# A change to a kernel

A Trainium2 kernel in raw Bass. Each change is traced through the code before it is run; then its result is given, and at the end why.

## The inputs

From the reference program:

~~~python
kernel_name = 'mk_cond_seq_d1_seqx_r2_5cddd0'
~~~

The reference program's inputs, by name, type and shape:

~~~text
x: float32 [64, 128, 512]
cond_1024: float32 [64, 512]
L0_cond_norm1_w: float32 [512]
L0_cond_film1_w: float32 [512, 1024]
L0_cond_film1_b: float32 [1024]
L0_cond_q_w: float32 [512, 512]
L0_cond_q_b: float32 [512]
L0_cond_k_w: float32 [512, 512]
L0_cond_k_b: float32 [512]
L0_cond_v_w: float32 [512, 512]
L0_cond_v_b: float32 [512]
L0_cond_proj_w: float32 [512, 512]
L0_cond_proj_b: float32 [512]
L0_cond_norm2_w: float32 [512]
L0_cond_film2_w: float32 [512, 1024]
L0_cond_film2_b: float32 [1024]
L0_cond_mlp_w1: float32 [512, 2048]
L0_cond_mlp_b1: float32 [2048]
L0_cond_mlp_w2: float32 [2048, 512]
L0_cond_mlp_b2: float32 [512]
~~~

## The kernel

This version passes the check below. Parts that the changes do not touch are left out, as marked.

~~~python
from contextlib import ExitStack
import concourse.bass as bass
from concourse import mybir
F32 = mybir.dt.float32
F32R = mybir.dt.float32r
ACT = mybir.ActivationFunctionType
ALU = mybir.AluOpType
AX_X = mybir.AxisListType.X
P = 128
EPS = 1e-6
GB = 4
TOK = GB * P
PAIR = 2 * TOK
KD = 4
D = KD * P
WARM_UP = 10
SBUF_BASE = 16512
RING = 8
WOUT = 8
SLOTS = 56
UP_ORDER = ("P1", "P6", "P7", "P5", "P2", "P4", "P3")
DOWN_ORDER = ("P1", "P5", "P6", "P7", "P2", "P4", "P3")
SPLIT_ORDER = ("P6", "P7", "P4", "P1", "P5", "P2", "P3")
PREP_ORDER = ("P1", "P2", "P4", "P5", "P6", "P7", "P3")
BANK = {"P1": 0, "P2": 0, "P6": 1, "P7": 2, "P4": 2, "P5": 3, "P3": 3}
FRESH = ("P1", "P6", "P7", "P5")
def column_map(KH):
    at, out = 0, {}
    for name, n in (("n1", KD), ("f1b", 2 * KD), ("bq", KD), ("bk", KD), ("bv", KD), ("bp", KD),
                    ("n2", KD), ("f2b", 2 * KD), ("b2", KD), ("b1", KH)):
        out[name] = (at, at + n)
        at += n
    return out
def split3(hi_a, lo_a, hi_b, lo_b):
    return ((hi_a, hi_b), (lo_a, hi_b), (hi_a, lo_b))
def tokens(b):
    return slice(b * P, (b + 1) * P)
def by_batch(a):
    return a.rearrange("p (b t) -> p b t", t=P)
def wait_used(engine, sem, uses):
    if uses > 0:
        engine.wait_ge(sem, uses)
def stream(p, phase, i):
    return 2 * SLOTS * p + SLOTS * phase + i
def cond_block_kernel(nc, x, xT, cols, bias_rows, condT, wqT, wkT, wq, wk, wvT, wp, wpT, f1w, f2w, w1, w2,
                      outT, x2T, wu, wd, rs, rs2):
    B, N, _ = x.shape
    H = w1.shape[1]
    KH = H // P
    HALF = KH // 2
    GROUPS = B // GB
    PAIRS = GROUPS // 2
    SCALE = float(D) ** -0.5
    ROOT_D = float(D) ** 0.5
    assert N == P and x.shape[2] == D and KH == 16 and GROUPS == 16
    LAST = GROUPS - 1
    CHUNKS = 2 * HALF // 2
# ... lines 58 to 66 left out
    with ExitStack() as ctx:
        def at(kb, name, shape, dt=F32):
            return nc.alloc_sbuf_tensor_at(name, shape, dt, offset=SBUF_BASE + int(kb * 1024))
        def sem(name):
            return ctx.enter_context(nc.semaphore(name))
        def sems(name, n):
            return [sem(f"{name}{i}") for i in range(n)]
        ring = [at(2 * r, f"ring{r}", [P, 2, 2, P], F32R) for r in range(RING)]
        x11, x12, x21, x22 = (at(16 + 16 * i, n, [P, HALF, TOK]) for i, n in enumerate(("x11", "x12", "x21", "x22")))
        stage_hi = [at(80 + 8 * r, f"stage_hi{r}", [P, 2, TOK], F32R) for r in range(2)]
        stage_lo = [at(84 + 8 * r, f"stage_lo{r}", [P, 2, TOK], F32R) for r in range(2)]
        sq_mlp = at(80, "sq_mlp", [P, KD, PAIR])
        sq_hi_mlp, sq_lo_mlp = at(84, "sq_hi_mlp", [P, PAIR], F32R), at(88, "sq_lo_mlp", [P, PAIR], F32R)
        hn = at(96, "hn", [P, KD, PAIR])
        op_at = {"P6": 112, "P4": 120, "P7": 128, "P1": 136, "P5": 144, "P2": 152, "P3": 160}
        op_hi = {q: at(kb, "op_hi_" + q, [P, 2, TOK], F32R) for q, kb in op_at.items()}
        op_lo = {q: at(kb + 4, "op_lo_" + q, [P, 2, TOK], F32R) for q, kb in op_at.items()}
        xres = at(168, "xres", [P, KD, PAIR])
        tmix_mlp = [at(168 + 4 * i, f"tmix{i}", [P, 2, TOK]) for i in range(3)]
# ... lines 86 to 90 left out
        def keep(name, shape, dt=F32):
            size = 4
            for n in shape[1:]:
                size *= n
            t = at(perm_at[0], name, shape, dt)
            perm_at[0] += -(-size // 32) * 32 / 1024
            return t
        film1, film2 = keep("film1", [P, 2 * KD, B]), keep("film2", [P, 2 * KD, B])
        vecs = keep("vecs", [P, cols.shape[1]])
        ident, ones_r = keep("ident", [P, P]), keep("ones_r", [P, P], F32R)
# ... lines 101 to 110 left out
                                      for i, n in enumerate(("qk_hi", "qk_lo", "vp_hi", "vp_lo")))
        h = [at(152, "h0", [P, KD, TOK]), at(48, "h1", [P, KD, TOK])]
        h_hi = [at(136, "h_hi0", [P, KD, TOK], F32R), at(56, "h_hi1", [P, KD, TOK], F32R)]
        h_lo = [at(144, "h_lo0", [P, KD, TOK], F32R), at(64, "h_lo1", [P, KD, TOK], F32R)]
        g, v = at(72, "g", [P, KD, TOK]), at(80, "v", [P, GB, D])
        probs, pT_sb = at(88, "probs", [P, GB, P]), at(90, "pT_sb", [P, TOK])
        key_bias, key_lo = at(92, "key_bias", [P, TOK]), at(92, "key_lo", [P, TOK], F32R)
        key_hi = at(94, "key_hi", [P, TOK], F32R)
        xT_in = [at(kb, f"xT_in{r}", [P, KD, TOK]) for r, kb in enumerate((168, 128, 176))]
        x_tok = at(160, "x_tok", [P, GB, D])
        norm1_row = [at(184 + 2 * r, f"norm1_row{r}", [P, TOK]) for r in range(2)]
        w1_src, w2_src = at(96, "w1_src", [P, KD, 2, 2 * P]), at(96, "w2_src", [P, 2, 2, D])
        w_sum = {q: at(104 + 2 * i, "w_sum" + q, [P, 2, 2, P]) for i, q in enumerate(("P5", "P6", "P7", "P3"))}
        w_out = [at(kb, f"w_out{r}", [P, 2, 2, 2, P], F32R)
                 for r, kb in enumerate((112, 116, 120, 124, 0, 4, 8, 12))]
        sq_attn = at(112, "sq_attn", [P, KD, PAIR])
        sq_hi_attn, sq_lo_attn = at(116, "sq_hi_attn", [P, PAIR], F32R), at(120, "sq_lo_attn", [P, PAIR], F32R)
        tmix_attn = [at(4 * i, f"tmix_attn{i}", [P, 2, TOK]) for i in range(3)]
        f1w_sb, f2w_sb = (at(0, n, [P, KD, 2 * D]) for n in ("f1w_sb", "f2w_sb"))
        wqT_sb, wkT_sb = at(96, "wqT_sb", [P, KD, D]), at(104, "wkT_sb", [P, KD, D])
        wq_hi, wq_lo, wk_hi, wk_lo = (at(112 + 8 * i, n, [P, KD, D], F32R)
                                      for i, n in enumerate(("wq_hi", "wq_lo", "wk_hi", "wk_lo")))
        wvT_sb, wp_sb = at(48, "wvT_sb", [P, KD, D]), at(56, "wp_sb", [P, KD, D])
# ... lines 134 to 138 left out
        psum = ctx.enter_context(nc.psum_tensor("psum", [P, 8, D], F32))
        ps = [psum[:, i, :] for i in range(8)]
        gv = [ps[2 * j] for j in range(KD)]
        score, pT, out_ps = ps[1], ps[3], (ps[5], ps[7])
# ... lines 143 to 145 left out
        def bank(q, s):
            return ps[2 * BANK[q] + s]
        def banks(q):
            return psum[:, 2 * BANK[q]:2 * BANK[q] + 2, :]
        sums_attn = (ps[3], ps[7])
        sums_mlp = (ps[1], ps[3])
        def col(name):
            return vecs[:, cmap[name][0]:cmap[name][1]]
        b11, b12 = hn[:, 0:2, 0:TOK], hn[:, 0:2, TOK:PAIR]
        b21, b22 = hn[:, 2:4, 0:TOK], hn[:, 2:4, TOK:PAIR]
        def tmix(m):
            return tmix_attn if m == 0 else tmix_mlp
        def op_source(m, q):
            t2, t3, t4 = tmix(m)
            return {"P1": b11, "P2": b21, "P3": b22, "P5": b12, "P6": t2[:], "P7": t3[:], "P4": t4[:]}[q]
        OPERANDS_AT = (0, 1, 6, 12, 13, 14, 22)
        down_source = {"P1": x11, "P5": x12, "P6": x12, "P7": x11, "P2": x21, "P4": x12, "P3": x22}
        def weight_blocks(c):
            if c < CHUNKS // 2:
                def view(k, r):
                    return w1_src[:, k:k + 2, r, :].rearrange("p t (j c) -> p j t c", c=P)
                return view(0, 0), view(2, 0), view(0, 1), view(2, 1)
            def view(r, d):
                return w2_src[:, :, r, d:d + 2 * P].rearrange("p j (t c) -> p j t c", c=P)
            return view(0, 0), view(1, 0), view(0, 2 * P), view(1, 2 * P)
        def x2_halves(n):
            return 32 * (n // 3 + 1)
# ... lines 173 to 189 left out
        x_scaled, h_done_dve, h_done_act, h_hi_done, h_lo_done, key_done = (
            sem(n) for n in ("x_scaled", "h_done_dve", "h_done_act", "h_hi_done", "h_lo_done", "key_done"))
        key_hi_done, key_lo_done, key_row_full, key_col_done, key_scaled_done, top_added = (
            sem(n) for n in ("key_hi_done", "key_lo_done", "key_row_full", "key_col_done", "key_scaled_done", "top_added"))
# ... lines 194 to 200 left out
        sq_done, sq_added, sq_hi_done, sq_lo_done, stat_full, stat_read, stat_loaded = (
            sem(n) for n in ("sq_done", "sq_added", "sq_hi_done", "sq_lo_done", "stat_full", "stat_read", "stat_loaded"))
        eps2_done, rstd2_done, rstd2_stored, row2_loaded = (
            sem(n) for n in ("eps2_done", "rstd2_done", "rstd2_stored", "row2_loaded"))
        hn_scaled, mod_dve, mod_act, mixed, op_hi_done, op_lo_done = (
            sem(n) for n in ("hn_scaled", "mod_dve", "mod_act", "mixed", "op_hi_done", "op_lo_done"))
# ... lines 207 to 216 left out
        def up_slot(p, jj, q):
            return stream(p, 0, 7 * jj + UP_ORDER.index(q)) + 1
        def down_slot(p, q):
            return stream(p, 1, HALF * DOWN_ORDER.index(q) + HALF - 1) + 1
# ... lines 221 to 223 left out
            def load_x_tok(m):
                wait_used(sp, summed, GB * m)
                sp.dma_start(x_tok[:], x_groups[m]).then_inc(x_tok_loaded, 16)
            def load_xT(m):
                sp.dma_start(xT_in[m % 3][:], xT_chunks[:, :, TOK * m:TOK * m + TOK]).then_inc(xT_loaded[m % 3], 16)
            def store_x2(m, half):
                sp.wait_ge(out_read, GB * m + 2 * half + 2)
                sp.dma_start(x2T_chunks[:, 2 * half:2 * half + 2, TOK * m:TOK * m + TOK],
                             xT_in[m % 3][:, 2 * half:2 * half + 2, :]).then_inc(x2_stored[m % 3], 16)
            def norm1_to_row(m):
                sp.wait_ge(rstd_done, m + 1)
                sp.dma_start(rs[m].rearrange("(p j) -> p j", p=P), rstd[:]).then_inc(rstd_stored, 16)
            def load_norm1_row(m):
                sp.wait_ge(rstd_stored, 16 * m + 16)
                sp.dma_start(norm1_row[m % 2][:], rs[m:m + 1, :].broadcast_to([P, TOK])).then_inc(row_loaded[m % 2], 16)
            def load_w_src(c):
                if c == 0:
                    sp.wait_ge(vp_full, KD)
                wait_used(sp, w_split, 7 * c)
                for r in range(2):
                    if c < CHUNKS // 2:
                        sp.dma_start(w1_src[:, :, r, :],
                                     w1_chunks[:, :, r, 2 * P * c:2 * P * c + 2 * P]).then_inc(w_src_loaded, 16)
                    else:
                        j = 2 * c - CHUNKS
                        sp.dma_start(w2_src[:, :, r, :], w2_chunks[:, j:j + 2, r, :]).then_inc(w_src_loaded, 16)
# ... lines 250 to 260 left out
            def load_hn_part(m, k):
                sp.dma_start(hn[:, k, :], x2T_chunks[:, k, PAIR * m:PAIR * m + PAIR]).then_inc(hn_loaded[k], 16)
            def hn_free(m, operands=7):
                if m == 0:
                    for r in range(WOUT):
                        sp.wait_ge(w_stored[r], 16 * (7 * CHUNKS // WOUT))
                else:
                    sp.wait_ge(op_lo_done, 7 * (m - 1) + operands)
                for n in (2 * m, 2 * m + 1):
                    sp.wait_ge(x2_stored[n % 3], x2_halves(n))
            def load_hn(m):
                hn_free(m)
                for k in range(KD):
                    load_hn_part(m, k)
            def spread_sums(m):
                sp.wait_ge(stat_read, 2 * m + 2)
                sp.dma_start(sumsq2[:], norm2_row[0:1, :].rearrange("o (p j) -> o p j", p=P)).then_inc(stat_loaded, 16)
            def norm2_to_row(m):
                sp.wait_ge(rstd2_done, m + 1)
                sp.dma_start(rs2[m].rearrange("(p j) -> p j", p=P), rstd2[:]).then_inc(rstd2_stored, 16)
            def load_norm2_row(m):
                sp.wait_ge(rstd2_stored, 16 * m + 16)
                sp.dma_start(norm2_row[:], rs2[m:m + 1, :].broadcast_to([P, PAIR])).then_inc(row2_loaded, 16)
            def load_slot(w):
                i = w % SLOTS
                if w == 0:
                    sp.wait_ge(op_lo_done, 3)
                if w >= RING:
                    sp.wait_ge(slot_done, w - RING + 1)
                src = wu if (w // SLOTS) % 2 == 0 else wd
                sp.dma_start(ring[w % RING][:].bitcast(F32).rearrange("p t h c -> p (t h c)"),
                             src[i]).then_inc(slot_loaded[w % RING], 16)
            def load_by_rows(w_sb, bias_sb, w, bias, loaded_sem):
                sp.dma_start(w_sb[:], w.rearrange("(k p) n -> p k n", p=P)).then_inc(loaded_sem, 16)
                sp.dma_start(bias_sb[:], bias_rows[bias:bias + 1, :].broadcast_to([P, D])).then_inc(loaded_sem, 16)
# ... lines 296 to 358 left out
            def store_out(p, rows, half, ready, count):
                sp.wait_ge(ready, count)
                t = PAIR * p + TOK * half
                sp.dma_start(outT_chunks[:, 2 * rows:2 * rows + 2, t:t + TOK],
                             xres[:, 2 * rows:2 * rows + 2, TOK * half:TOK * half + TOK]).then_inc(stored, 16)
# ... lines 364 to 415 left out
            def norm1(m):
                pool.wait_ge(summed, GB * m + GB)
                wait_used(pool, rstd_stored, 16 * m)
                nc.gpsimd.tensor_tensor(rstd[:], sumsq[:], eps_sum[:].broadcast_to([P, GB]),
                                        ALU.add).then_inc(eps_added, 1)
                pool.wait_ge(eps_added, m + 1)
                nc.gpsimd.tensor_tensor(rstd[:], rstd[:], minus_half[:].broadcast_to([P, GB]),
                                        ALU.pow).then_inc(rstd_done, 1)
            def norm2(m):
                pool.wait_ge(stat_loaded, 16 * m + 16)
                wait_used(pool, rstd2_stored, 16 * m)
                nc.gpsimd.tensor_tensor(rstd2[:], sumsq2[:], eps_sum[:].broadcast_to([P, 2 * GB]),
                                        ALU.add).then_inc(eps2_done, 1)
                pool.wait_ge(eps2_done, m + 1)
                nc.gpsimd.tensor_tensor(rstd2[:], rstd2[:], minus_half[:].broadcast_to([P, 2 * GB]),
                                        ALU.pow).then_inc(rstd2_done, 1)
            def sum_weights(c):
                a11, a12, a21, a22 = weight_blocks(c)
                s1, s2, s3, s4 = (w_sum[q][:] for q in ("P5", "P6", "P7", "P3"))
                pool.wait_ge(w_src_loaded, 32 * c + 32)
                nc.gpsimd.tensor_tensor(s1, a21, a22, ALU.add).then_inc(w_mixed, 1)
                nc.gpsimd.tensor_tensor(s3, a11, a21, ALU.subtract).then_inc(w_mixed, 1)
                pool.wait_ge(w_mixed, 4 * c + 1)
                nc.gpsimd.tensor_tensor(s2, s1, a11, ALU.subtract).then_inc(w_mixed, 1)
                pool.wait_ge(w_mixed, 4 * c + 3)
                nc.gpsimd.tensor_tensor(s4, a12, s2, ALU.subtract).then_inc(w_mixed, 1)
# ... lines 442 to 475 left out
        def _(pe):
            def product(bank_ap, steps, full):
                for t, (a, b) in enumerate(steps):
                    mm = pe.matmul(bank_ap, a, b, start=t == 0, stop=t == len(steps) - 1)
                if full is not None:
                    mm.then_inc(full, 1)
            def film_product(f, w, j):
                product(film_ps[f][:, j, :], [(w[:, k, tokens(j)], condT_sb[:, k, :]) for k in range(KD)],
                        film_full if j == 2 * KD - 1 else None)
            def weight_product(w, k, into, full, a_hi, a_lo, b_hi, b_lo):
                pe.wait_ge(weights_hi, 2 * (KD * w + k) + 2)
                pe.wait_ge(weights_lo, 2 * (KD * w + k) + 2)
                for c in range(KD):
                    for t, (a, b) in enumerate(split3(a_hi[:, k, tokens(c)], a_lo[:, k, tokens(c)],
                                                      b_hi[:, k, :], b_lo[:, k, :])):
                        mm = pe.matmul(into[c], a, b, start=k == 0 and t == 0, stop=k == KD - 1 and t == 2)
                    if k == KD - 1:
                        mm.then_inc(full, 1)
# ... lines 494 to 510 left out
            def v_product(n, b):
                p = n % 2
                pe.wait_ge(g_read, GB * n + b + 1)
                product(gv[b], [t for k in range(KD) for t in split3(
                    h_hi[p][:, k, tokens(b)], h_lo[p][:, k, tokens(b)], vp_hi[:, k, :], vp_lo[:, k, :])], v_full)
            def key_row(n):
                pe.wait_ge(key_hi_done, n + 1)
                pe.wait_ge(key_lo_done, n + 1)
                wait_used(pe, pT_read, n)
                product(pT, [(ones_r[:], key_hi[:]), (ones_r[:], key_lo[:])], key_row_full)
            def scores(n):
                pe.wait_ge(g_read, GB * n + GB)
                wait_used(pe, exp_done, GB * n)
                for b in range(GB):
                    product(score_b[:, b, :],
                            [(g[:, k, tokens(b)], h[n % 2][:, k, tokens(b)]) for k in range(KD)],
                            scored if b == GB - 1 else None)
            def transpose_probs(n):
                pe.wait_ge(probs_scaled, n + 1)
                wait_used(pe, pT_read, n)
                for b in range(GB):
                    mm = pe.transpose(pT[:, tokens(b)], probs[:, b, :], ident[:])
                mm.then_inc(pT_full, 1)
            def output(n, d):
                if d == 0:
                    pe.wait_ge(pT_read, n + 1)
                    pe.wait_ge(v_read, GB * n + GB)
                wait_used(pe, out_read, GB * n + d - 1)
                for b in range(GB):
                    mm = pe.matmul(out_ps[d % 2][:, tokens(b)], v[:, b, tokens(d)], pT_sb[:, tokens(b)],
                                   start=True, stop=True)
                mm.then_inc(out_full, 1)
            def sum_features(m, hi, lo, into):
                pe.wait_ge(sq_hi_done, m + 1)
                pe.wait_ge(sq_lo_done, m + 1)
                for f in range(2):
                    t = slice(TOK * f, TOK * f + TOK)
                    product(into[f], [(ones_r[:], hi[:, t]), (ones_r[:], lo[:, t])], stat_full if f == 1 else None)
            def up(p, jj, q):
                s, w = jj % 2, stream(p, 0, 7 * jj + UP_ORDER.index(q))
                if jj == 0:
                    pe.wait_ge(op_lo_done, 7 * p + SPLIT_ORDER.index(q) + 1)
                if q in FRESH:
                    if jj < 2 and p > 0:
                        pe.wait_ge({"P1": down_c11, "P6": down_u2, "P7": down_c21, "P5": down_c12}[q], p)
                    elif jj >= 2:
                        pe.wait_ge({"P1": gelu11, "P6": up_u2, "P7": up_c21, "P5": up_c12}[q], HALF * p + jj - 1)
                    if q == "P1" and jj == 3 and p < PAIRS - 1:
                        pe.wait_ge(stat_read, 2 * p + 4)
                else:
                    pe.wait_ge({"P2": up_p1_copied, "P4": up_v, "P3": up_c22}[q], HALF * p + jj + 1)
                pe.wait_ge(slot_loaded[w % RING], 16 * (w // RING + 1))
                a, to = ring[w % RING], bank(q, s)
                steps = [t for kt in range(2) for t in split3(a[:, kt, 0, :], a[:, kt, 1, :],
                                                              op_hi[q][:, kt, :], op_lo[q][:, kt, :])]
                for t, (wt, b) in enumerate(steps):
                    mm = pe.matmul(to, wt, b, start=q in FRESH and t == 0, stop=t == len(steps) - 1,
                                   skip_group_check=True)
                mm.then_inc(slot_done, 1)
            def down(p, q, ss):
                i = DOWN_ORDER.index(q)
                st = 28 * p + 4 * i + ss
                w = stream(p, 1, HALF * i + 2 * ss)
                r = st % 2
                if ss == 0:
                    if q in FRESH:
                        pe.wait_ge({"P1": gelu11, "P5": up_c12, "P6": up_u2, "P7": up_c21}[q], HALF * p + HALF)
                    else:
                        pe.wait_ge({"P2": down_p1_copied, "P4": down_v, "P3": down_c22}[q], p + 1)
                pe.wait_ge(hi_done, st + 1)
                for e in range(2):
                    pe.wait_ge(slot_loaded[(w + e) % RING], 16 * ((w + e) // RING + 1))
                    a = ring[(w + e) % RING]
                    for dt in range(2):
                        for part in range(2):
                            mm = pe.matmul(bank(q, dt), a[:, dt, part, :], stage_hi[r][:, e, :],
                                           start=q in FRESH and ss == 0 and e == 0 and part == 0, stop=False,
                                           skip_group_check=True)
                mm.then_inc(hi_used, 1)
                pe.wait_ge(lo_done, st + 1)
                for e in range(2):
                    a = ring[(w + e) % RING]
                    for dt in range(2):
                        mm = pe.matmul(bank(q, dt), a[:, dt, 0, :], stage_lo[r][:, e, :], start=False,
                                       stop=ss == 3 and e == 1, skip_group_check=True)
                    mm.then_inc(slot_done, 1)
# ... lines 597 to 614 left out
            for n in range(GROUPS):
# ... lines 616 to 621 left out
                v_product(n, 0)
                scores(n)
                v_product(n, 1)
                if n == 11:
                    pe.wait_ge(out_read, GB * n)
                    pe.wait_ge(bias_done, n + 1)
                    sum_features(0, sq_hi_attn, sq_lo_attn, sums_attn)
                v_product(n, 2)
                if n == 10:
                    pe.wait_ge(loaded["f2w"], 16)
                    pe.wait_ge(out_read, GB * n)
                    for j in range(2 * KD):
                        film_product(1, f2w_sb, j)
# ... lines 635 to 653 left out
            for p in range(PAIRS):
                for jj in range(HALF):
                    for q in UP_ORDER:
                        if p == 0 and jj == 0 and q in ("P1", "P6"):
                            continue
                        if p == 0 and jj == 1 and q in ("P5", "P7"):
                            pe.wait_ge(out_read, GB * GROUPS - (q == "P7"))
                        up(p, jj, q)
                        if q == "P6" and jj == 2 and p < PAIRS - 1:
                            pe.wait_ge(gelu11, HALF * p + 2)
                            pe.wait_ge(up_u2, HALF * p + 2)
                            sum_features(p + 1, sq_hi_mlp, sq_lo_mlp, sums_mlp)
                for q in DOWN_ORDER:
                    for ss in range(4):
                        down(p, q, ss)
        @block.scalar
        def _(act):
            def sum_squares(m):
                act.wait_ge(x_tok_loaded, 16 * m + 16)
                wait_used(act, rstd_done, m)
                for b in range(GB):
                    nc.scalar.activation(x_tok[:, b, :], x_tok[:, b, :], ACT.Square,
                                         accum_out=sumsq[:, b:b + 1]).then_inc(summed, 1)
            def modulate(m, k):
                act.wait_ge(x_scaled, KD * m + k + 1)
                for b in range(GB):
                    at_b = h[m % 2][:, k, tokens(b)]
                    c = GB * m + b
                    last = nc.scalar.activation(at_b, at_b, ACT.Identity, bias=film1[:, KD + k, c:c + 1],
                                                scale=film1[:, k, c:c + 1])
                last.then_inc(h_done_act, 1)
            def h_high(m, k):
                if k < 2:
                    act.wait_ge(h_done_dve, 2 * m + k + 1)
                else:
                    act.wait_ge(h_done_act, 2 * m + k - 1)
                nc.scalar.copy(h_hi[m % 2][:, k, :], h[m % 2][:, k, :]).then_inc(h_hi_done, 1)
            def key_high(n):
                act.wait_ge(key_done, KD * n + KD)
                wait_used(act, key_row_full, n)
                nc.scalar.copy(key_hi[:], key_bias[:]).then_inc(key_hi_done, 1)
            def keep_g(n, j):
                act.wait_ge(g_full, GB * n + j + 1)
                nc.scalar.activation(g[:, j, :], gv[j], ACT.Identity, bias=wk_bq[:, j:j + 1]).then_inc(g_read, 1)
            def keep_v(n, b):
                act.wait_ge(v_full, GB * n + b + 1)
                nc.scalar.copy(v[:, b, :], gv[b]).then_inc(v_read, 1)
            def qk_high(c):
                act.wait_ge(prod_full, c + 1)
                nc.scalar.copy(qk_hi[:, c, :], gv[c]).then_inc(prod_hi, 1)
            def vp_high(c):
                act.wait_ge(vp_full, c + 1)
                nc.scalar.copy(vp_hi[:, c, :], vp_ps[c]).then_inc(vp_hi_done, 1)
            def squares_of_pair(m, into, ks=range(KD)):
                for k in ks:
                    act.wait_ge(hn_loaded[k], 16 * m + 16)
                    nc.scalar.activation(into[:, k, :], hn[:, k, :], ACT.Square).then_inc(sq_done, 1)
            def sums_high(m, squares, hi):
                act.wait_ge(sq_added, 3 * m + 3)
                nc.scalar.copy(hi[:], squares[:, 0, :]).then_inc(sq_hi_done, 1)
            def keep_sums(m, source):
                act.wait_ge(stat_full, m + 1)
                wait_used(act, hn_scaled, KD * m)
                for f in range(2):
                    nc.scalar.copy(norm2_row[0:1, TOK * f:TOK * f + TOK], source[f][0:1, :]).then_inc(stat_read, 1)
            def modulate_pair(m, k):
                act.wait_ge(hn_scaled, KD * m + k + 1)
                for b in range(2 * GB):
                    at_b, c = hn[:, k, tokens(b)], 2 * GB * m + b
                    last = nc.scalar.activation(at_b, at_b, ACT.Identity, bias=film2[:, KD + k, c:c + 1],
                                                scale=film2[:, k, c:c + 1])
                last.then_inc(mod_act, 1)
            def operand_high(m, q):
                act.wait_ge(mixed, 4 * m + {"P6": 2, "P7": 3}.get(q, 4))
                nc.scalar.copy(op_hi[q][:], op_source(m, q)).then_inc(op_hi_done, 1)
            def gelu(sem_done, into, jj, source, tile):
                nc.scalar.activation(into[:, jj, :], source, ACT.Gelu,
                                     bias=col("b1")[:, tile:tile + 1]).then_inc(sem_done, 1)
            def gelu_12(p, jj):
                act.wait_ge(up_c12, HALF * p + jj + 1)
                gelu(gelu12, x12, jj, x12[:, jj, :], jj)
            def stage_high(st):
                p, i, ss = st // 28, st % 28 // 4, st % 4
                q = DOWN_ORDER[i]
                if st >= 2:
                    act.wait_ge(hi_used, st - 1)
                    act.wait_ge(lo_done, st - 1)
                ready, count = {"P1": (gelu11, 2), "P5": (x_t1, 2), "P6": (x_t2, 1), "P7": (x_t3, 1), "P2": (gelu21, 2),
                                "P4": (x_t4, 1), "P3": (gelu22, 2)}[q]
                act.wait_ge(ready, count * (4 * p + ss + 1))
                nc.scalar.copy(stage_hi[st % 2][:], down_source[q][:, 2 * ss:2 * ss + 2, :]).then_inc(hi_done, 1)
            for k in range(KD):
                if k == 2:
                    sum_squares(0)
                act.wait_ge(qk_loaded[k], 32)
                for hi, src in ((wq_hi, wqT_sb), (wk_hi, wkT_sb)):
                    nc.scalar.copy(hi[:, k, :], src[:, k, :]).then_inc(weights_hi, 1)
            for k in range(KD):
                act.wait_ge(vp_loaded[k], 32)
                for hi, src in ((wv_hi, wvT_sb), (wp_hi, wp_sb)):
                    nc.scalar.copy(hi[:, k, :], src[:, k, :]).then_inc(weights_hi, 1)
            for c in range(KD):
                qk_high(c)
# ... lines 757 to 768 left out
            for n in range(GROUPS):
# ... lines 770 to 807 left out
                act.wait_ge(pT_full, n + 1)
                nc.scalar.copy(pT_sb[:], pT).then_inc(pT_read, 1)
                if n < LAST:
                    keep_g(n + 1, 0)
                    if n == 9:
                        squares_of_pair(0, sq_attn, (0, 1))
                    keep_g(n + 1, 1)
                    key_high(n + 1)
                    if n == 9:
                        squares_of_pair(0, sq_attn, (2, 3))
                    if n == 10:
                        sums_high(0, sq_attn, sq_hi_attn)
            for p in range(PAIRS):
                more = p < PAIRS - 1
                for jj in range(HALF):
                    s, at_step = jj % 2, HALF * p + jj + 1
                    act.wait_ge(slot_done, up_slot(p, jj, "P1"))
                    if jj >= 2:
                        act.wait_ge(up_u2, at_step - 2)
                    nc.scalar.copy(p1_copy[:, s, :], bank("P1", s)).then_inc(up_p1_copied, 1)
                    if jj > 0:
                        gelu_12(p, jj - 1)
# ... lines 830 to 833 left out
                        stage_high(28 * p + 1)
                    act.wait_ge(up_c22, at_step)
                    gelu(gelu22, x22, jj, x22[:, jj, :], HALF + jj)
                    if jj == 0 and more:
                        squares_of_pair(p + 1, sq_mlp)
                    if jj == 1 and more:
                        sums_high(p + 1, sq_mlp, sq_hi_mlp)
                    if jj in (5, 6) and more:
                        modulate_pair(p + 1, 2 * (jj - 5))
                    act.wait_ge(slot_done, up_slot(p, jj, "P2"))
                    gelu(gelu11, x11, jj, bank("P2", s), jj)
                    act.wait_ge(up_c21, at_step)
                    gelu(gelu21, x21, jj, x21[:, jj, :], HALF + jj)
                gelu_12(p, HALF - 1)
                for k in range(28):
# ... lines 849 to 853 left out
                    if k == 3:
                        act.wait_ge(slot_done, down_slot(p, "P1"))
                        nc.scalar.copy(p1_copy[:], banks("P1")).then_inc(down_p1_copied, 1)
                    if 17 <= k < 21:
                        rows, half = ((1, 1), (0, 1), (1, 0), (0, 0))[k - 17]
# ... lines 859 to 864 left out
        def _(dve):
            def qk_low(c):
                dve.wait_ge(prod_hi, c + 1)
                dve.tensor_tensor(qk_lo[:, c, :], gv[c], qk_hi[:, c, :].bitcast(F32),
                                  ALU.subtract).then_inc(prod_lo, 1)
            def vp_low(c):
                dve.wait_ge(vp_hi_done, c + 1)
                dve.tensor_tensor(vp_lo[:, c, :], vp_ps[c], vp_hi[:, c, :].bitcast(F32),
                                  ALU.subtract).then_inc(vp_lo_done, 1)
            def film_coefs(f, film, bias, norm_w):
                dve.wait_ge(film_full, f + 1)
                for k in range(KD):
                    dve.tensor_scalar(film[:, k, :], film_ps[f][:, k, :], one_plus[:, f, k:k + 1],
                                      col(norm_w)[:, k:k + 1], ALU.add, ALU.mult)
                    last = dve.tensor_scalar(film[:, KD + k, :], film_ps[f][:, KD + k, :],
                                             col(bias)[:, KD + k:KD + k + 1], None, ALU.add)
                last.then_inc(film_read, 1)
            def weights_low(w, k, a_sb, a_hi, a_lo, b_sb, b_hi, b_lo):
                dve.wait_ge(weights_hi, 2 * (KD * w + k) + 2)
                for src, hi, lo in ((a_sb, a_hi, a_lo), (b_sb, b_hi, b_lo)):
                    dve.tensor_tensor(lo[:, k, :], src[:, k, :], hi[:, k, :].bitcast(F32),
                                      ALU.subtract).then_inc(weights_lo, 1)
            def scale_x(m):
                dve.wait_ge(xT_loaded[m % 3], 16 * (m // 3) + 16)
                dve.wait_ge(row_loaded[m % 2], 16 * (m // 2) + 16)
                for k in range(KD):
                    dve.scalar_tensor_tensor(by_batch(h[m % 2][:, k, :]), by_batch(xT_in[m % 3][:, k, :]), ROOT_D,
                                             by_batch(norm1_row[m % 2][:]), ALU.mult, ALU.mult).then_inc(x_scaled, 1)
            def modulate(m, k):
                dve.wait_ge(x_scaled, KD * m + k + 1)
                for b in range(GB):
                    at_b, c = h[m % 2][:, k, tokens(b)], GB * m + b
                    last = dve.tensor_scalar(at_b, at_b, film1[:, k, c:c + 1], film1[:, KD + k, c:c + 1],
                                             ALU.mult, ALU.add)
                last.then_inc(h_done_dve, 1)
            def h_low(m, k):
                dve.wait_ge(h_hi_done, KD * m + k + 1)
                dve.tensor_tensor(h_lo[m % 2][:, k, :], h[m % 2][:, k, :], h_hi[m % 2][:, k, :].bitcast(F32),
                                  ALU.subtract).then_inc(h_lo_done, 1)
            def key_terms(n):
                hn_, kb = h[n % 2], key_bias
                wait_used(dve, key_row_full, n)
                dve.wait_ge(h_done_act, 2 * n + 2)
                dve.wait_ge(h_done_dve, 2 * n + 2)
                dve.tensor_scalar(kb[:], hn_[:, 0, :], wq_bk[:, 0:1], bq_bk[:], ALU.mult, ALU.add).then_inc(key_done, 1)
                for k in range(1, KD):
                    dve.wait_ge(key_done, KD * n + k)
                    dve.scalar_tensor_tensor(kb[:], hn_[:, k, :], wq_bk[:, k:k + 1], kb[:], ALU.mult,
                                             ALU.add).then_inc(key_done, 1)
            def key_low(n):
                dve.wait_ge(key_hi_done, n + 1)
                dve.tensor_tensor(key_lo[:], key_bias[:], key_hi[:].bitcast(F32), ALU.subtract).then_inc(key_lo_done, 1)
            def key_column(n):
                dve.wait_ge(key_row_full, n + 1)
                wait_used(dve, pT_full, n)
                for b in range(GB):
                    dve.tensor_tensor_reduce(probs[:, b, :], pT[:, tokens(b)], ident[:], 1.0, 0.0, ALU.mult, ALU.add,
                                             key_col[:, b:b + 1]).then_inc(key_col_done, 1)
                dve.wait_ge(key_col_done, GB * n + GB)
                dve.tensor_scalar(key_scaled[:], key_col[:], SCALE, None, ALU.mult).then_inc(key_scaled_done, 1)
            def add_output(n, d):
                dve.wait_ge(out_full, GB * n + d + 1)
                at_d = xT_in[n % 3][:, d, :]
                dve.scalar_tensor_tensor(at_d, out_ps[d % 2], attn_col[:, d:d + 1], at_d, ALU.add,
                                         ALU.add).then_inc(out_read, 1)
            def add_squares(m, squares):
                dve.wait_ge(sq_done, KD * m + 4)
                dve.tensor_tensor(squares[:, 0, :], squares[:, 0, :], squares[:, 1, :], ALU.add).then_inc(sq_added, 1)
                dve.tensor_tensor(squares[:, 2, :], squares[:, 2, :], squares[:, 3, :], ALU.add).then_inc(sq_added, 1)
                dve.wait_ge(sq_added, 3 * m + 2)
                dve.tensor_tensor(squares[:, 0, :], squares[:, 0, :], squares[:, 2, :], ALU.add).then_inc(sq_added, 1)
            def sums_low(m, squares, hi, lo):
                dve.wait_ge(sq_hi_done, m + 1)
                dve.tensor_tensor(lo[:], squares[:, 0, :], hi[:].bitcast(F32), ALU.subtract).then_inc(sq_lo_done, 1)
            def scale_pair(m, ks):
                dve.wait_ge(row2_loaded, 16 * m + 16)
                for k in ks:
                    dve.scalar_tensor_tensor(by_batch(hn[:, k, :]), by_batch(hn[:, k, :]), ROOT_D,
                                             by_batch(norm2_row[:]), ALU.mult, ALU.mult).then_inc(hn_scaled, 1)
            def modulate_pair(m, k):
                dve.wait_ge(hn_scaled, KD * m + k + 1)
                for b in range(2 * GB):
                    at_b, c = hn[:, k, tokens(b)], 2 * GB * m + b
                    last = dve.tensor_scalar(at_b, at_b, film2[:, k, c:c + 1], film2[:, KD + k, c:c + 1],
                                             ALU.mult, ALU.add)
                last.then_inc(mod_dve, 1)
            def mix_t1(m):
                dve.wait_ge(mod_act, 2 * m + 1)
                dve.wait_ge(mod_dve, 2 * m + 1)
                dve.tensor_tensor(b12, b12, b11, ALU.subtract).then_inc(mixed, 1)
            def mix_t2(m):
                dve.wait_ge(mod_act, 2 * m + 2)
                dve.wait_ge(mod_dve, 2 * m + 2)
                dve.wait_ge(mixed, 4 * m + 1)
                if m == 1:
                    for n in (LAST - 1, LAST):
                        dve.wait_ge(x2_stored[n % 3], x2_halves(n))
                if m > 1:
                    dve.wait_ge(stored, 64 * (m - 1))
                dve.tensor_tensor(tmix(m)[0][:], b22, b12, ALU.subtract).then_inc(mixed, 1)
            def mix_t3(m):
                dve.wait_ge(mixed, 4 * m + 2)
                dve.tensor_tensor(tmix(m)[1][:], tmix(m)[0][:], b11, ALU.subtract).then_inc(mixed, 1)
            def mix_t4(m):
                dve.wait_ge(mixed, 4 * m + 2)
                dve.tensor_tensor(tmix(m)[2][:], b21, tmix(m)[0][:], ALU.subtract).then_inc(mixed, 1)
            def operand_low(m, q):
                dve.wait_ge(op_hi_done, 7 * m + SPLIT_ORDER.index(q) + 1)
                dve.tensor_tensor(op_lo[q][:], op_source(m, q), op_hi[q][:].bitcast(F32),
                                  ALU.subtract).then_inc(op_lo_done, 1)
            def bias_column(w_sb, bias_sb, into, loaded_sem, done):
                dve.wait_ge(loaded_sem, 32)
                for k in range(KD):
                    dve.tensor_tensor_reduce(w_sb[:, k, :], w_sb[:, k, :], bias_sb[:], 1.0, 0.0, ALU.mult, ALU.add,
                                             into[:, k:k + 1]).then_inc(done, 1)
            dve.wait_ge(loaded["vecs"], 16)
            dve.tensor_tensor_reduce(bq_bk_terms[:], col("bq"), col("bk"), 1.0, 0.0, ALU.mult, ALU.add,
                                     bq_bk[:]).then_inc(bq_bk_done, 1)
            for f, b in enumerate(("f1b", "f2b")):
                dve.tensor_scalar(one_plus[:, f, :], col(b)[:, 0:KD], 1.0, None, ALU.add).then_inc(one_plus_done, 1)
            for k in range(KD):
                weights_low(0, k, wqT_sb, wq_hi, wq_lo, wkT_sb, wk_hi, wk_lo)
# ... lines 987 to 1010 left out
            for n in range(GROUPS):
# ... lines 1012 to 1015 left out
                if n < LAST:
                    wait_used(dve, scored, n)
                    scale_x(n + 1)
                    modulate(n + 1, 0)
                    modulate(n + 1, 1)
                if n == 11:
                    sums_low(0, sq_attn, sq_hi_attn, sq_lo_attn)
                if n == 13:
                    scale_pair(0, (3,))
                if n == 14:
                    modulate_pair(0, 3)
                if n == LAST:
                    mix_t4(0)
# ... lines 1029 to 1033 left out
                dve.wait_ge(top_done, n + 1)
                dve.tensor_tensor(top[:], top[:], key_col[:], ALU.add).then_inc(top_added, 1)
                dve.wait_ge(top_added, n + 1)
                dve.wait_ge(key_scaled_done, n + 1)
                dve.scalar_tensor_tensor(exp_bias[:], top[:], -SCALE, key_scaled[:], ALU.mult,
                                         ALU.add).then_inc(bias_done, 1)
                if n == 0:
                    bias_column(wpT_sb, bv_row, attn_col, wpT_loaded, wp_bv_done)
                    dve.wait_ge(wp_bv_done, KD)
                    dve.tensor_tensor(attn_col[:], attn_col[:], col("bp"), ALU.add).then_inc(attn_col_done, 1)
                dve.wait_ge(exp_done, GB * n + GB)
                dve.reciprocal(rden[:], den[:]).then_inc(rden_done, 1)
# ... lines 1046 to 1070 left out
            add_output(LAST, 3)
            def join_up(sem_done, into, q, s, other):
                dve.tensor_tensor(into, bank(q, s), other[:, s, :], ALU.add).then_inc(sem_done, 1)
            def turn_12(p, jj):
                dve.wait_ge(gelu12, HALF * p + jj + 1)
                dve.wait_ge(gelu11, HALF * p + jj + 1)
                dve.tensor_tensor(x12[:, jj, :], x12[:, jj, :], x11[:, jj, :], ALU.subtract).then_inc(x_t1, 1)
            def stage_low(st):
                p, i, ss = st // 28, st % 28 // 4, st % 4
                dve.wait_ge(hi_done, st + 1)
                if st >= 2:
                    dve.wait_ge(slot_done, stream((st - 2) // 28, 1, 2 * ((st - 2) % 28) + 2))
                dve.tensor_tensor(stage_lo[st % 2][:], down_source[DOWN_ORDER[i]][:, 2 * ss:2 * ss + 2, :],
                                  stage_hi[st % 2][:].bitcast(F32), ALU.subtract).then_inc(lo_done, 1)
            def turn(sem_done, into, a, b, ss, own, own_count):
                dve.wait_ge(own, own_count)
                at_s = slice(2 * ss, 2 * ss + 2)
                dve.tensor_tensor(into[:, at_s, :], a[:, at_s, :], b[:, at_s, :], ALU.subtract).then_inc(sem_done, 1)
            def join_down(p, q, sem_done, into, other):
                dve.wait_ge(slot_done, down_slot(p, q))
                dve.tensor_tensor(into, banks(q), other, ALU.add).then_inc(sem_done, 1)
            def add_residual(p, into, other, i):
                dve.wait_ge(b2_added, 8 * p + 2 * i + 2)
                dve.tensor_tensor(into, other[:], into, ALU.add).then_inc(pre_added, 1)
            c11, c12, c21, c22 = (xres[:, 2 * r:2 * r + 2, TOK * f:TOK * f + TOK] for r in range(2) for f in range(2))
            T4_AT = (16, 17, 18, 20)
            for p in range(PAIRS):
                more = p < PAIRS - 1
                for jj in range(HALF):
# ... lines 1100 to 1121 left out
                        stage_low(28 * p + 1)
                        if more:
                            mix_t2(p + 1)
                    dve.wait_ge(slot_done, up_slot(p, jj, "P4"))
                    join_up(up_c21, x21[:, jj, :], "P4", s, u2)
                    if jj == 1 and more:
                        sums_low(p + 1, sq_mlp, sq_hi_mlp, sq_lo_mlp)
                    dve.wait_ge(slot_done, up_slot(p, jj, "P3"))
                    join_up(up_c12, x12[:, jj, :], "P3", s, u2)
                    if jj == 0 and more:
                        add_squares(p + 1, sq_mlp)
                if more:
                    mix_t3(p + 1)
# ... lines 1135 to 1172 left out
def kernel(**inputs):
# ... lines 1174 to 1176 left out
    def get(name):
        return np.asarray(inputs["L0_cond_" + name])
    def columns(v):
        return v.reshape(-1, P).T
# ... lines 1181 to 1194 left out
    args = [nc.dram_tensor(k, v.shape, mybir.dt.from_np(v.dtype), kind="ExternalInput").ap()
# ... lines 1196 to 1198 left out
    outT = nc.dram_tensor("out_dram", flat, F32, kind="ExternalOutput").ap()
    def scratch(name, dims):
        return nc.dram_tensor(name, dims, F32, kind="Internal").ap()
# ... lines 1202 to 1207 left out
~~~

## The check

Each version is built for the chip and then run in the instruction-level simulator with its race detector on. The run must end, and the outputs must be finite and agree with the reference within bounds. A version can fail by a data race, a semaphore race, a deadlock, NaN or inf, wrong values, a read of memory that it has not written, or a refusal by the build. The simulator fills memory that was never written with NaN and refuses most reads of bytes that still belong to an earlier tile. The race detector takes semaphore waits and drains, with what follows from them, as order. Queue order serves between TensorE's matmuls and transposes, except in the row-tile case below; on another engine it does not order a compute instruction's write after an earlier compute instruction's read, whatever the distance. It also counts as data races, when nothing orders them, two engines on one PSUM bank and 32-partition quadrant, reads included; two matmuls from different row tiles of one tiling mode into one bank and quadrant; and two Pool instructions in which different Q7 cores both read or both write the same 16 partitions, the cores being counted from each operand's start partition. A wait on an engine's compute instruction covers its earlier compute instructions. Most reads of SBUF or PSUM bytes last written under another tensor's name are refused, padding included.

## Change 1, to the kernel above

~~~diff
--- before.py
+++ after.py
@@ -7,6 +7,7 @@
 ALU = mybir.AluOpType
 AX_X = mybir.AxisListType.X
 P = 128
+HALF_P = 64
 EPS = 1e-6
 GB = 4
 TOK = GB * P
@@ -76,7 +77,7 @@
         stage_hi = [at(80 + 8 * r, f"stage_hi{r}", [P, 2, TOK], F32R) for r in range(2)]
         stage_lo = [at(84 + 8 * r, f"stage_lo{r}", [P, 2, TOK], F32R) for r in range(2)]
         sq_mlp = at(80, "sq_mlp", [P, KD, PAIR])
-        sq_hi_mlp, sq_lo_mlp = at(84, "sq_hi_mlp", [P, PAIR], F32R), at(88, "sq_lo_mlp", [P, PAIR], F32R)
+        sq_halves_mlp = at(84, "sq_halves_mlp", [P, PAIR], F32R)
         hn = at(96, "hn", [P, KD, PAIR])
         op_at = {"P6": 112, "P4": 120, "P7": 128, "P1": 136, "P5": 144, "P2": 152, "P3": 160}
         op_hi = {q: at(kb, "op_hi_" + q, [P, 2, TOK], F32R) for q, kb in op_at.items()}
@@ -114,8 +115,8 @@
         h_lo = [at(144, "h_lo0", [P, KD, TOK], F32R), at(64, "h_lo1", [P, KD, TOK], F32R)]
         g, v = at(72, "g", [P, KD, TOK]), at(80, "v", [P, GB, D])
         probs, pT_sb = at(88, "probs", [P, GB, P]), at(90, "pT_sb", [P, TOK])
-        key_bias, key_lo = at(92, "key_bias", [P, TOK]), at(92, "key_lo", [P, TOK], F32R)
-        key_hi = at(94, "key_hi", [P, TOK], F32R)
+        key_bias = at(92, "key_bias", [P, TOK])
+        key_halves = at(94, "key_halves", [P, TOK], F32R)
         xT_in = [at(kb, f"xT_in{r}", [P, KD, TOK]) for r, kb in enumerate((168, 128, 176))]
         x_tok = at(160, "x_tok", [P, GB, D])
         norm1_row = [at(184 + 2 * r, f"norm1_row{r}", [P, TOK]) for r in range(2)]
@@ -124,7 +125,7 @@
         w_out = [at(kb, f"w_out{r}", [P, 2, 2, 2, P], F32R)
                  for r, kb in enumerate((112, 116, 120, 124, 0, 4, 8, 12))]
         sq_attn = at(112, "sq_attn", [P, KD, PAIR])
-        sq_hi_attn, sq_lo_attn = at(116, "sq_hi_attn", [P, PAIR], F32R), at(120, "sq_lo_attn", [P, PAIR], F32R)
+        sq_halves_attn = at(116, "sq_halves_attn", [P, PAIR], F32R)
         tmix_attn = [at(4 * i, f"tmix_attn{i}", [P, 2, TOK]) for i in range(3)]
         f1w_sb, f2w_sb = (at(0, n, [P, KD, 2 * D]) for n in ("f1w_sb", "f2w_sb"))
         wqT_sb, wkT_sb = at(96, "wqT_sb", [P, KD, D]), at(104, "wkT_sb", [P, KD, D])
@@ -517,7 +518,7 @@
                 pe.wait_ge(key_hi_done, n + 1)
                 pe.wait_ge(key_lo_done, n + 1)
                 wait_used(pe, pT_read, n)
-                product(pT, [(ones_r[:], key_hi[:]), (ones_r[:], key_lo[:])], key_row_full)
+                product(pT, [(ones_r[:], key_halves[:])], key_row_full)
             def scores(n):
                 pe.wait_ge(g_read, GB * n + GB)
                 wait_used(pe, exp_done, GB * n)
@@ -540,12 +541,12 @@
                     mm = pe.matmul(out_ps[d % 2][:, tokens(b)], v[:, b, tokens(d)], pT_sb[:, tokens(b)],
                                    start=True, stop=True)
                 mm.then_inc(out_full, 1)
-            def sum_features(m, hi, lo, into):
+            def sum_features(m, halves, into):
                 pe.wait_ge(sq_hi_done, m + 1)
                 pe.wait_ge(sq_lo_done, m + 1)
                 for f in range(2):
                     t = slice(TOK * f, TOK * f + TOK)
-                    product(into[f], [(ones_r[:], hi[:, t]), (ones_r[:], lo[:, t])], stat_full if f == 1 else None)
+                    product(into[f], [(ones_r[:], halves[:, t])], stat_full if f == 1 else None)
             def up(p, jj, q):
                 s, w = jj % 2, stream(p, 0, 7 * jj + UP_ORDER.index(q))
                 if jj == 0:
@@ -625,7 +626,7 @@
                 if n == 11:
                     pe.wait_ge(out_read, GB * n)
                     pe.wait_ge(bias_done, n + 1)
-                    sum_features(0, sq_hi_attn, sq_lo_attn, sums_attn)
+                    sum_features(0, sq_halves_attn, sums_attn)
                 v_product(n, 2)
                 if n == 10:
                     pe.wait_ge(loaded["f2w"], 16)
@@ -662,7 +663,7 @@
                         if q == "P6" and jj == 2 and p < PAIRS - 1:
                             pe.wait_ge(gelu11, HALF * p + 2)
                             pe.wait_ge(up_u2, HALF * p + 2)
-                            sum_features(p + 1, sq_hi_mlp, sq_lo_mlp, sums_mlp)
+                            sum_features(p + 1, sq_halves_mlp, sums_mlp)
                 for q in DOWN_ORDER:
                     for ss in range(4):
                         down(p, q, ss)
@@ -689,9 +690,9 @@
                     act.wait_ge(h_done_act, 2 * m + k - 1)
                 nc.scalar.copy(h_hi[m % 2][:, k, :], h[m % 2][:, k, :]).then_inc(h_hi_done, 1)
             def key_high(n):
-                act.wait_ge(key_done, KD * n + KD)
+                act.wait_ge(key_done, (KD + 1) * n + KD + 1)
                 wait_used(act, key_row_full, n)
-                nc.scalar.copy(key_hi[:], key_bias[:]).then_inc(key_hi_done, 1)
+                nc.scalar.copy(key_halves[0:HALF_P, :], key_bias[0:HALF_P, :]).then_inc(key_hi_done, 1)
             def keep_g(n, j):
                 act.wait_ge(g_full, GB * n + j + 1)
                 nc.scalar.activation(g[:, j, :], gv[j], ACT.Identity, bias=wk_bq[:, j:j + 1]).then_inc(g_read, 1)
@@ -708,9 +709,9 @@
                 for k in ks:
                     act.wait_ge(hn_loaded[k], 16 * m + 16)
                     nc.scalar.activation(into[:, k, :], hn[:, k, :], ACT.Square).then_inc(sq_done, 1)
-            def sums_high(m, squares, hi):
-                act.wait_ge(sq_added, 3 * m + 3)
-                nc.scalar.copy(hi[:], squares[:, 0, :]).then_inc(sq_hi_done, 1)
+            def sums_high(m, squares, halves):
+                act.wait_ge(sq_added, 4 * m + 4)
+                nc.scalar.copy(halves[0:HALF_P, :], squares[0:HALF_P, 0, :]).then_inc(sq_hi_done, 1)
             def keep_sums(m, source):
                 act.wait_ge(stat_full, m + 1)
                 wait_used(act, hn_scaled, KD * m)
@@ -816,7 +817,7 @@
                     if n == 9:
                         squares_of_pair(0, sq_attn, (2, 3))
                     if n == 10:
-                        sums_high(0, sq_attn, sq_hi_attn)
+                        sums_high(0, sq_attn, sq_halves_attn)
             for p in range(PAIRS):
                 more = p < PAIRS - 1
                 for jj in range(HALF):
@@ -837,7 +838,7 @@
                     if jj == 0 and more:
                         squares_of_pair(p + 1, sq_mlp)
                     if jj == 1 and more:
-                        sums_high(p + 1, sq_mlp, sq_hi_mlp)
+                        sums_high(p + 1, sq_mlp, sq_halves_mlp)
                     if jj in (5, 6) and more:
                         modulate_pair(p + 1, 2 * (jj - 5))
                     act.wait_ge(slot_done, up_slot(p, jj, "P2"))
@@ -903,17 +904,20 @@
                                   ALU.subtract).then_inc(h_lo_done, 1)
             def key_terms(n):
                 hn_, kb = h[n % 2], key_bias
-                wait_used(dve, key_row_full, n)
                 dve.wait_ge(h_done_act, 2 * n + 2)
                 dve.wait_ge(h_done_dve, 2 * n + 2)
                 dve.tensor_scalar(kb[:], hn_[:, 0, :], wq_bk[:, 0:1], bq_bk[:], ALU.mult, ALU.add).then_inc(key_done, 1)
                 for k in range(1, KD):
-                    dve.wait_ge(key_done, KD * n + k)
+                    dve.wait_ge(key_done, (KD + 1) * n + k)
                     dve.scalar_tensor_tensor(kb[:], hn_[:, k, :], wq_bk[:, k:k + 1], kb[:], ALU.mult,
                                              ALU.add).then_inc(key_done, 1)
+                dve.wait_ge(key_done, (KD + 1) * n + KD)
+                dve.tensor_tensor(kb[0:HALF_P, :], kb[0:HALF_P, :], kb[HALF_P:P, :], ALU.add).then_inc(key_done, 1)
+                dve.wait_ge(key_done, (KD + 1) * n + KD + 1)
             def key_low(n):
                 dve.wait_ge(key_hi_done, n + 1)
-                dve.tensor_tensor(key_lo[:], key_bias[:], key_hi[:].bitcast(F32), ALU.subtract).then_inc(key_lo_done, 1)
+                dve.tensor_tensor(key_halves[HALF_P:P, :], key_bias[0:HALF_P, :], key_halves[0:HALF_P, :].bitcast(F32),
+                                  ALU.subtract).then_inc(key_lo_done, 1)
             def key_column(n):
                 dve.wait_ge(key_row_full, n + 1)
                 wait_used(dve, pT_full, n)
@@ -931,11 +935,16 @@
                 dve.wait_ge(sq_done, KD * m + 4)
                 dve.tensor_tensor(squares[:, 0, :], squares[:, 0, :], squares[:, 1, :], ALU.add).then_inc(sq_added, 1)
                 dve.tensor_tensor(squares[:, 2, :], squares[:, 2, :], squares[:, 3, :], ALU.add).then_inc(sq_added, 1)
-                dve.wait_ge(sq_added, 3 * m + 2)
+                dve.wait_ge(sq_added, 4 * m + 2)
                 dve.tensor_tensor(squares[:, 0, :], squares[:, 0, :], squares[:, 2, :], ALU.add).then_inc(sq_added, 1)
-            def sums_low(m, squares, hi, lo):
+                dve.wait_ge(sq_added, 4 * m + 3)
+                dve.tensor_tensor(squares[0:HALF_P, 0, :], squares[0:HALF_P, 0, :], squares[HALF_P:P, 0, :],
+                                  ALU.add).then_inc(sq_added, 1)
+                dve.wait_ge(sq_added, 4 * m + 4)
+            def sums_low(m, squares, halves):
                 dve.wait_ge(sq_hi_done, m + 1)
-                dve.tensor_tensor(lo[:], squares[:, 0, :], hi[:].bitcast(F32), ALU.subtract).then_inc(sq_lo_done, 1)
+                dve.tensor_tensor(halves[HALF_P:P, :], squares[0:HALF_P, 0, :], halves[0:HALF_P, :].bitcast(F32),
+                                  ALU.subtract).then_inc(sq_lo_done, 1)
             def scale_pair(m, ks):
                 dve.wait_ge(row2_loaded, 16 * m + 16)
                 for k in ks:
@@ -1019,7 +1028,7 @@
                     modulate(n + 1, 0)
                     modulate(n + 1, 1)
                 if n == 11:
-                    sums_low(0, sq_attn, sq_hi_attn, sq_lo_attn)
+                    sums_low(0, sq_attn, sq_halves_attn)
                 if n == 13:
                     scale_pair(0, (3,))
                 if n == 14:
@@ -1125,7 +1134,7 @@
                     dve.wait_ge(slot_done, up_slot(p, jj, "P4"))
                     join_up(up_c21, x21[:, jj, :], "P4", s, u2)
                     if jj == 1 and more:
-                        sums_low(p + 1, sq_mlp, sq_hi_mlp, sq_lo_mlp)
+                        sums_low(p + 1, sq_mlp, sq_halves_mlp)
                     dve.wait_ge(slot_done, up_slot(p, jj, "P3"))
                     join_up(up_c12, x12[:, jj, :], "P3", s, u2)
                     if jj == 0 and more:
~~~

### Trace

1. The hunks, in order.
 - `HALF_P = 64` is added.
 - `sq_hi_mlp` and `sq_lo_mlp` (84 and 88 KiB) become one `sq_halves_mlp` at 84.
 - `key_hi` (94) and `key_lo` (92, aliasing `key_bias`) become `key_halves` at 94.
 - `sq_hi_attn` and `sq_lo_attn` (116 and 120) become `sq_halves_attn` at 116.
 - `key_row` and `sum_features` issue one matmul per output, not two; callers follow.
 - `key_high` waits on `key_done` at 5n+5 and copies 64 partitions.
 - `sums_high` waits on `sq_added` at 4m+4 and copies 64 partitions.
 - `key_terms` loses `wait_used(dve, key_row_full, n)`, and gains a fold of partitions 64–127 onto 0–63 with waits around it.
 - `key_low` writes partitions 64–127 of `key_halves`.
 - `add_squares` gains a similar fold; `sums_low` writes partitions 64–127.

2. Is the arithmetic right? After the fold, rows 0–63 of `key_bias` hold row p plus row p+64. `key_halves[0:64]` holds the rounded value and `key_halves[64:128]` the remainder. One product with `ones_r` over 128 partitions sums both, which is the old total. The same holds for the squares. `product` with one step gives `start` and `stop` both true, so each bank opens fresh. `key_row_full` and `stat_full` keep one increment per call.

3. Do the `key_done` counts agree? There is one `tensor_scalar`, three `scalar_tensor_tensor` and one fold: 5 per call. For n = 0 the inner waits are 1, 2, 3, the fold waits for 4, and the closing wait is 5; `key_high(0)` waits for 5. For n = 7 the base is 35: waits 36, 37, 38, then 39, then 40, and `key_high(7)` waits for 40. For n = 15 the base is 75 and the end 80. All printed waits match, and the increments come from one engine in a chained order.

4. Do the `sq_added` counts agree? There are 4 per call. At m = 0 the third add waits for 2, the fold for 3, the closing wait and `sums_high` for 4. At m = 4 these are 18, 19, 20. At m = 7 they are 30, 31, 32. No printed wait keeps a factor of 3. Neither new closing wait can block for ever, because its increment comes from the instruction just issued.

5. Does `sq_halves_mlp` damage the squares? `sq_mlp` covers 80–96 KiB, so index 0 is 80–84 and index 1 is 84–88; the halves lie on index 1. Index 1 is last read by the first add, while `sums_high` waits for the fourth. `sums_low` waits for `sq_hi_done`. The attention copy, 112–128 with halves at 116–120, has the same geometry. All 128 partitions of the halves are written under that name, 0–63 by ScalarE and 64–127 by VectorE, and `sum_features` waits for `sq_hi_done` and `sq_lo_done`. No byte under an older name is read.

6. Is `key_halves` safe across groups? `key_high(n)` waits for `key_row_full` at n, so the matmul of n−1 has read both halves before ScalarE rewrites the lower one. `key_low(n)` waits for `key_hi_done` at n+1, which follows that wait and orders the upper write as well. `key_row(n)` waits for both halves.

7. Does removing the `key_row_full` wait expose `key_bias`? `key_lo` no longer aliases it, so the matmul is not a reader any more. The readers outside `key_terms` are `key_high(n)`, ordered for VectorE by the `key_hi_done` wait in `key_low(n)`, and `key_low(n)` itself. That last read, followed by the write in `key_terms(n+1)`, still needs an order, since the check does not let VectorE's queue order a write after a read. `key_column(n)` waits for `key_row_full` at n+1, which follows `key_lo_done` at n+1. It has to precede the printed `top` plus `key_col` add of iteration n. The call of `key_terms(n+1)` lies in left-out lines; it needs `modulate(n+1, ...)`, issued in iteration n. Its exact position relative to `key_column(n)` is not printed, so no race is shown.

8. Are the new VectorE operands legal? The fold is `dve.tensor_tensor(kb[0:HALF_P, :], kb[0:HALF_P, :], kb[HALF_P:P, :], ALU.add)`. Both inputs are SBUF, in0 starting at partition 0 (quadrant 0) and in1 at partition 64 (quadrant 2). The fold in `add_squares` has the same pair, `squares[0:HALF_P, 0, :]` and `squares[HALF_P:P, 0, :]`.

9. Does the added wait settle this? `dve.wait_ge(key_done, (KD + 1) * n + KD + 1)` and `dve.wait_ge(sq_added, 4 * m + 4)` stand directly after the folds and close that hang. The same section has a second, separate rule: the compiler back end compares the start partitions of the SBUF inputs of `tensor_tensor` and refuses the instruction, NCC_IBIR297, when they differ. Here they are 0 and 64. A semaphore wait does not alter start partitions, so this rule is not met.

10. Do the other shifted instructions fall under the rule? In `key_low` both inputs, `key_bias[0:64]` and `key_halves[0:64]`, start at partition 0 and only the output starts at 64; the stated comparison covers inputs. `sums_low` is alike. The ScalarE copies start at 0 on both sides. Only the two folds conflict.

11. Weighing. Counts, buffer lifetimes and arithmetic hold on the printed lines, and the hang is closed by the waits. What remains is the pair of folds whose SBUF inputs start at 0 and 64. If the build applies the stated start-partition comparison, it stops before any simulated access. The doubt is whether this build reaches that verifier; without it the version would probably run correctly. The forecast is a refusal at build, first at the fold in `key_terms` or `add_squares`.

Verdict before the run: the build refuses it (chance of passing: 42 in 100).

### Result

The version passed the check. It also gave the right result on a Trainium2 chip.

## Why change 1 passed

A near version failed with a data race:

~~~text
RaceCondition: Serialization hazard (Vector (DVE) instruction with SBUF inputs in different quadrants then Vector (DVE) read through the second SBUF read interface): the earlier instruction is DVE instruction #611 and engine DVE is only synchronized with DVE instructions through #610 when the current instruction issues; the earlier instruction's two SBUF tensor inputs start in different quadrants (groups of 32 partitions), the current one has two SBUF tensor inputs or may run in a two-port perf mode (trn2: and reads a quadrant of the earlier one's second input), and the engine does not wait until it is empty before any instruction after the earlier one, the current one included: it can hang. [cut]
~~~

From that version to this one:

~~~diff
--- before.py
+++ after.py
@@ -914,4 +914,5 @@
                 dve.wait_ge(key_done, (KD + 1) * n + KD)
                 dve.tensor_tensor(kb[0:HALF_P, :], kb[0:HALF_P, :], kb[HALF_P:P, :], ALU.add).then_inc(key_done, 1)
+                dve.wait_ge(key_done, (KD + 1) * n + KD + 1)
             def key_low(n):
                 dve.wait_ge(key_hi_done, n + 1)
@@ -940,4 +941,5 @@
                 dve.tensor_tensor(squares[0:HALF_P, 0, :], squares[0:HALF_P, 0, :], squares[HALF_P:P, 0, :],
                                   ALU.add).then_inc(sq_added, 1)
+                dve.wait_ge(sq_added, 4 * m + 4)
             def sums_low(m, squares, halves):
                 dve.wait_ge(sq_hi_done, m + 1)
~~~

The most fragile places are the two new folds, `kb[0:HALF_P, :]` plus `kb[HALF_P:P, :]` and its twin on `squares`. Their SBUF inputs start at partitions 0 and 64, quadrants 0 and 2. The Trainium skill (VectorE: DVE Perf Modes) says such an instruction can hang with a later VectorE instruction that reads a quadrant of its second input through the second SBUF read interface, unless a wait or an explicit drain comes between, or an instruction after the first, up to and including that later one, is held.

The lines that close this are `dve.wait_ge(key_done, (KD + 1) * n + KD + 1)` and `dve.wait_ge(sq_added, 4 * m + 4)`. Each waits for its fold's own increment, the fifth and the fourth of its call: 5 at n = 0, 80 at n = 15, 4 at m = 0, 32 at m = 7.

The near version lacks exactly these two lines. Its message says DVE is synchronized only through #610 when the current instruction issues, so #611 is still open. #611 is likely the fold in `key_terms`; the message does not name it, and the cut text leaves the later instruction unnamed. A version with only one wait was not run. The rule is stated by both the skill page and the message. Separately from the simulator pass, the chip run gave the right result.

The trace in hindsight. Steps 9 and 11 went wrong; step 10's comparison of start partitions holds. Step 9 correctly closed the hang, then took the page's sentence that the compiler back end "refuses the instruction with error NCC_IBIR297 when they differ" as certain to apply to this build. Step 11 voiced the doubt and still ranked the refusal first. The version was built and ran on a chip, so for these two folds the result disagrees with that sentence; why the refusal did not occur is not shown.

The diff itself pointed the other way: a wait on the fold's own increment directly after each fold, the order that the page's hang rule asks for. The page alone could not settle that the refusal was absent.

Step 7 left the reuse of `key_bias` open and overlooked a candidate: `dve.wait_ge(h_done_dve, 2 * n + 2)`, which covers VectorE instructions issued before the last `modulate` it counts. Whether `key_low` is among them depends on call order. The recounts in steps 3 and 4 hold.

To carry over. When a VectorE instruction gets two SBUF inputs starting in different quadrants, check that a wait that covers it or an explicit drain stands before the next VectorE instruction that reads a quadrant of its second input through the second SBUF read interface, or that an instruction after the first, up to and including that later one, is held. Do not forecast a build refusal from the page's NCC_IBIR297 sentence alone, since this build accepted such a `tensor_tensor`.
